# A change to a kernel

A Trainium2 kernel in raw Bass for eight cores. Each change is traced through the code before it is run; then its result is given, and at the end why.

## The inputs

From the reference program:

~~~python
kernel_name = 'mk_seq_postln_d1_jaxref_1024_8d5edd'
~~~

The reference program's inputs, by name, type and shape, before any split over the cores:

~~~text
L0_attn_x: float32 [8, 4096, 1024]
L0_attn_ln1_w: float32 [1024]
L0_attn_ln1_b: float32 [1024]
L0_attn_ln2_w: float32 [1024]
L0_attn_ln2_b: float32 [1024]
L0_attn_time_decay: float32 [1024]
L0_attn_time_first: float32 [1024]
L0_attn_time_mix_k: float32 [1, 1, 1024]
L0_attn_time_mix_v: float32 [1, 1, 1024]
L0_attn_time_mix_r: float32 [1, 1, 1024]
L0_attn_w_key: float32 [1024, 1024]
L0_attn_w_value: float32 [1024, 1024]
L0_attn_w_recept: float32 [1024, 1024]
L0_attn_w_output: float32 [1024, 1024]
L0_attn_f_time_mix_k: float32 [1, 1, 1024]
L0_attn_f_time_mix_r: float32 [1, 1, 1024]
L0_attn_f_w_key: float32 [1024, 4096]
L0_attn_f_w_recept: float32 [1024, 1024]
L0_attn_f_w_value: float32 [4096, 1024]
L0_ffn_w_gate: int32 [3072, 1024]
L0_ffn_w_up: int32 [3072, 1024]
L0_ffn_w_down: int32 [1024, 3072]
~~~

## The kernel

This version passes the check below. Parts that the changes do not touch are left out, as marked.

~~~python
import contextlib
import numpy as np
import concourse.bass as bass
import concourse.mybir as mybir
from concourse.bass_utils import run_bass_kernel_spmd
F32 = mybir.dt.float32
BF16 = mybir.dt.bfloat16
I32 = mybir.dt.int32
AF = mybir.ActivationFunctionType
ALU = mybir.AluOpType
AX = mybir.AxisListType
T, D, FH, HH = 4096, 1024, 4096, 3072
DC = D // 128
FC = FH // 128
HC = HH // 128
S127 = 1.0 / 127.0
EPS = 1e-5
HEAD = 30.0
NA = T // 512
NC = T // 256
NU = NA * DC
PARAMS = ("ln1w", "ln1b", "ln2w", "ln2b", "tdec", "tfir", "tmk", "tmv", "tmr", "ftmk", "ftmr")
def build():
    nc = bass.Bass("TRN2", target_bir_lowering=False)
    stack = contextlib.ExitStack()
    def dram(name, shape, dtype, kind="Internal"):
        return nc.dram_tensor(name, shape, dtype, kind=kind).ap()
    IN = "ExternalInput"
    x_h = dram("x", [T, D], F32, IN)
    wk_h = dram("wk", [D, D], F32, IN)
    wv_h = dram("wv", [D, D], F32, IN)
    wr_h = dram("wr", [D, D], F32, IN)
    wo_h = dram("wo", [D, D], F32, IN)
    fwk_h = dram("fwk", [D, FH], F32, IN)
    fwr_h = dram("fwr", [D, D], F32, IN)
    fwv_h = dram("fwv", [FH, D], F32, IN)
    wg_h = dram("wg", [D, HH], I32, IN)
    wu_h = dram("wu", [D, HH], I32, IN)
    wd_h = dram("wd", [HH, D], I32, IN)
    pp_h = dram("pp", [128, len(PARAMS) * DC], F32, IN)
    out_h = dram("out", [T, D], F32, "ExternalOutput")
    w_d = dram("w_d", [NA, DC, 128, 3, 512], F32)
    y_d = dram("y_d", [NA, 128, DC, 512], BF16)
    x1_tm = dram("x1_tm", [T, D], F32)
# ... lines 45 to 51 stand in the diff
    bank = [ps[:, b, :] for b in range(8)]
    def sem(name):
        return stack.enter_context(nc.semaphore(name))
    def sems(name, n):
        return [sem(f"{name}_{j}") for j in range(n)]
    def f32v(c0, *shape):
        n = int(np.prod(shape))
        ap = sb[:, c0:c0 + n]
        return ap.rearrange("p (a b) -> p a b", a=shape[0]) if len(shape) > 1 else ap
    def bf16v(c0, *shape):
        n = int(np.prod(shape)) // 2
        ap = sb[:, c0:c0 + n].bitcast(BF16)
        if len(shape) == 2:
            return ap.rearrange("p (a b) -> p a b", a=shape[0])
        if len(shape) == 3:
            return ap.rearrange("p (a b c) -> p a b c", a=shape[0], b=shape[1])
        return ap
    ident = f32v(0, 128)
    pp = f32v(128, len(PARAMS), DC)
    P = {p: pp[:, j, :] for j, p in enumerate(PARAMS)}
    wv_, dw, eu, Lw, mhalf = (f32v(216 + 8 * j, 8) for j in range(5))
# ... lines 73 to 78 stand in the diff
    agg = [f32v(464 + 2 * j, 2) for j in range(2)]
    rstd = [f32v(468 + j, 1) for j in range(2)]
    vare = [f32v(470 + j, 1) for j in range(2)]
    Z0 = 488
    wt2 = [f32v(Z0 + 1560 * j, 3, 520) for j in range(2)]
    AB = f32v(Z0 + 3120, 2, 520)
    yb2 = [bf16v(Z0 + 4160 + 256 * j, 512) for j in range(2)]
    stg = [f32v(Z0 + 4672 + 1024 * j, 2, 512) for j in range(3)]
    wo_sb = bf16v(Z0 + 8192, DC, 1024)
    xt4 = [f32v(Z0 + 12288 + 1024 * j, 1024) for j in range(4)]
    yc2 = [bf16v(Z0 + 12288 + 1024 * j, DC, 256) for j in range(2)]
    n2t = [f32v(Z0 + 14336 + 1024 * j, 1024) for j in range(2)]
    fwv_sb = bf16v(Z0, FC, 1024)
    Y0 = Z0 + 16384
    fwk_sb = [bf16v(Y0 + c, DC, 512) for c in (0, 2048, 16384, 18432, 4096, 8192, 6144, 10240)]
    w_sb = {p: [bf16v(Y0 + 4096 + 4096 * j + 2048 * h, DC, 512) for h in range(2)]
            for j, p in enumerate("kvr")}
    fwr_sb = bf16v(Y0 + 12288, DC, 1024)
# ... lines 97 to 103 stand in the diff
    mx = {p: bf16v(X0 + 4104 + 2048 * j, DC, 512) for j, p in enumerate("kvr")}
    stg.append(f32v(X0 + 10248, 2, 512))
    xn2 = f32v(X0, DC, 257)
    x1t = [f32v(X0 + c, 1024) for c in (2056, 3080, 4616)]
    dn2 = [f32v(X0 + 4104 + 256 * j, 256) for j in range(2)]
    rt2 = [f32v(X0 + 5656 + 1024 * j, 1024) for j in range(2)]
    fst = [bf16v(X0 + 7704 + 512 * j, 2, 4, 128) for j in range(4)]
    sfs = [bf16v(X0 + 9752 + 512 * j, 1024) for j in range(2)]
    d2s, dvs, ers = stg[0:2], stg[2:4], [stg[0], stg[2], stg[1], stg[3]]
    ini_pool, ini_par, ini_act = sem("ini_pool"), sem("ini_par"), sem("ini_act")
    w_in = {p: sems("w_" + p, 2) for p in "kv"}
    w_r, w_o, w_fr, w_fk = sem("w_r"), sem("w_o"), sem("w_fr"), sems("w_fk", 8)
    A_x = sems("A_x", 4)
    A_st, A_pl, A_ap = sem("A_st"), sem("A_pl"), sem("A_ap")
    A_tp, A_ev, A_cy = sem("A_tp"), sem("A_ev"), sem("A_cy")
    A_v0, A_p0, A_a0 = (sem("A_" + n) for n in ("v0", "p0", "a0"))
    A_dn, A_mk, A_mv, A_mr = sem("A_dn"), sem("A_mk"), sem("A_mv"), sem("A_mr")
    A_mm = sem("A_mm")
    A_km, A_bm, A_nm, A_d2, A_dv, A_er = (
        sem("A_" + n) for n in ("km", "bm", "nm", "d2", "dv", "er"))
    A_mb, A_f = sem("A_mb"), sem("A_f")
    A_o2, A_ov, A_oe = sems("A_o2", 2), sems("A_ov", 2), sems("A_oe", 4)
    W_ld, W_in, W_sc, W_cp = sems("W_ld", 2), sem("W_in"), sem("W_sc"), sem("W_cp")
    W_nd, W_ln, W_y, W_o = sem("W_nd"), sem("W_ln"), sem("W_y"), sems("W_o", 2)
    C_y, C_x, C_so = sems("C_y", 2), sems("C_x", 3), sems("C_so", 3)
    C_wo, C_x1, C_st, C_pl, C_ap = (sem("C_" + n) for n in ("wo", "x1", "st", "pl", "ap"))
    C_tp, C_ev, C_cy, C_dn, C_mx = (sem("C_" + n) for n in ("tp", "ev", "cy", "dn", "mx"))
    C_mk, C_re, C_fo = sem("C_mk"), sem("C_re"), sems("C_fo", 4)
    C_sv, C_sa = sem("C_sv"), sem("C_sa")
    C_mr, C_sg, C_ro = sem("C_mr"), sem("C_sg"), sems("C_ro", 2)
# ... lines 134 to 137 left out
    def ln_factors(e, st, own, own0):
        e.tensor_scalar(st[:, 4:6], st[:, 0:2], -1.0 / D, None, ALU.mult).then_inc(own, 1)
        e.tensor_scalar(st[:, 8:10], st[:, 2:4], 1.0 / D, None, ALU.mult).then_inc(own, 1)
# ... lines 141 to 152 left out
    def ini_gpsimd(e):
# ... lines 154 to 156 left out
        e.memset(ident, 0.0).then_inc(ini_pool, 1)
# ... lines 158 to 178 left out
    def w_load(e, u):
        if u >= 2:
            e.wait_ge(W_y, u - 1)
        c, p = u // DC, u % DC // 2
        e.wait_ge(A_o2[p % 2], 16 * (2 * c + p // 2 + 1))
        e.wait_ge(A_ov[p % 2], 16 * (2 * c + p // 2 + 1))
        e.wait_ge(A_oe[p], 16 * (c + 1))
        e.dma_start(wt2[u % 2][:, :, 8:520], w_d[u // DC, u % DC]).then_inc(W_ld[u % 2], 16)
    def w_store(e, u):
        e.wait_ge(W_y, u + 1)
        e.dma_start(y_d[u // DC, :, u % DC, :], yb2[u % 2]).then_inc(W_o[u % 2], 16)
    def w_init(e, u):
        c, b = u // DC, u % DC
        if u >= 2:
            e.wait_ge(W_y, u - 1)
        if c == 0:
            e.memset(wt2[u % 2][:, 0:2, 7:8], 0.0).then_inc(W_in, 1)
        else:
            e.wait_ge(A_f, c)
            e.wait_ge(W_cp, u - DC + 1)
            e.tensor_scalar(wt2[u % 2][:, 0:2, 7:8].rearrange("p a b -> p (a b)"), cab[:, b, :],
                            fM[:, c, b:b + 1], None, ALU.mult).then_inc(W_in, 1)
    def w_carry(e, u):
        e.wait_ge(W_sc, 2 * u + 2)
        e.wait_ge(W_in, u + 1)
        e.tensor_copy(cab[:, u % DC, :], AB[:, :, 512:513].rearrange("p a b -> p (a b)")
                      ).then_inc(W_cp, 1)
    def w_scan(e, u):
        w, b = wt2[u % 2], u % DC
        e.wait_ge(W_ld[u % 2], 16 * (u // 2 + 1))
        e.wait_ge(W_in, u + 1)
        if u >= 1:
            e.wait_ge(W_nd, 2 * u)
            e.wait_ge(W_cp, u)
        for a in range(2):
            e.tensor_tensor_scan(AB[:, a, 0:513], dw[:, b:b + 1].to_broadcast([128, 513]),
                                 w[:, a, 7:520], 0.0, ALU.mult, ALU.add).then_inc(W_sc, 1)
    def w_ratio(e, u):
        w, b = wt2[u % 2], u % DC
        e.wait_ge(W_sc, 2 * u + 2)
        e.scalar_tensor_tensor(w[:, 0:2, 8:520], w[:, 0:2, 8:520], eu[:, b:b + 1],
                               AB[:, 0:2, 0:512], ALU.mult, ALU.add).then_inc(W_nd, 1)
        e.wait_ge(W_nd, 2 * u + 1)
        e.scalar_tensor_tensor(w[:, 2, 8:520], w[:, 2, 8:520], 1.0, w[:, 0, 8:520], ALU.add,
                               ALU.mult).then_inc(W_nd, 1)
    def w_recip(e, u):
        w = wt2[u % 2]
        e.wait_ge(W_nd, 2 * u + 2)
        e.activation(w[:, 2, 8:520], w[:, 2, 8:520], AF.Ln).then_inc(W_ln, 1)
        e.wait_ge(W_ln, 2 * u + 1)
        e.activation(w[:, 2, 8:520], w[:, 2, 8:520], AF.Exp, scale=-1.0).then_inc(W_ln, 1)
    def w_y(e, u):
        w = wt2[u % 2]
        e.wait_ge(W_ln, 2 * u + 2)
        e.wait_ge(W_nd, 2 * u + 2)
        if u >= 2:
            e.wait_ge(W_o[u % 2], 16 * (u // 2))
        e.scalar_tensor_tensor(yb2[u % 2], w[:, 1, 8:520], 1.0, w[:, 2, 8:520], ALU.mult,
                               ALU.mult).then_inc(W_y, 1)
# ... lines 238 to 244 stand in the diff
        if i >= 1:
            e.wait_ge(A_tp, 8 * i)
# ... lines 247 to 251 left out
    def a_sync(e):
        a_x_load(e, 0)
        for i in range(NA):
            u = a_unit(i)
            if i == NA - 1:
                e.wait_ge(W_o[0], 16 * 4)
                e.wait_ge(W_o[1], 16 * 4)
                e.wait_ge(A_tp, 8 * NA)
                c_y_load(e, 0)
            for p in range(4):
# ... lines 262 to 265 left out
                if p == 1 and i >= 1:
                    w_store(e, u)
                if p == 2 and 1 <= i < NA - 1:
                    w_load(e, a_unit(i + 1))
                if i == NA - 1:
                    if p == 0:
                        e.wait_ge(A_mr, 64)
                        c_x_load(e, 0)
                        c_x_load(e, 1)
                    elif p == 1:
                        w_load(e, u + 2)
                    elif p == 2:
                        c_y_load(e, 1)
            if i == NA - 1:
                e.wait_ge(A_mm, 24 * i + 14)
                c_x_load(e, 2)
# ... lines 282 to 288 stand in the diff
                    if p == 1 and i == 0:
                        w_load(e, a_unit(1))
                    elif p == 2:
# ... lines 292 to 298 stand in the diff
            e.wait_ge(A_v0, 2 * s + 2)
            ln_rstd(e, s, A_p0, 2 * s)
# ... lines 301 to 303 left out
        for i in range(NA):
# ... lines 305 to 309 left out
            if i >= 1:
                w_carry(e, u)
            if i < NA - 1:
                e.wait_ge(A_mr, 8 * i + 8)
                e.tensor_copy(xn[:, :, 0:1], xn[:, :, 512:513]).then_inc(A_cy, 1)
            if i == NA - 1:
                a_last_gpsimd(e, u)
                continue
            if i >= 1:
                w_carry(e, u + 1)
# ... lines 320 to 322 left out
            elif 3 <= i < 7:
                fwk_load(e, i - 3)
            if i < NA - 1:
                w_init(e, a_unit(i + 1))
                w_init(e, a_unit(i + 1) + 1)
            if i < NA - 2:
                a_factors(e, 2 * (i + 2) - 1)
                a_factors(e, 2 * (i + 2))
    def a_last_gpsimd(e, u):
        n = 24 * (NA - 1)
# ... lines 333 to 338 left out
        w_init(e, u + 2)
        w_carry(e, u + 1)
        c_factors(e, 0)
        a_carry_ln(e, NA - 1)
        e.wait_ge(A_mm, n + 14)
# ... lines 344 to 352 stand in the diff
        e.dma_start(fwk_sb[j], fwk_h.rearrange("(c p) o -> p c o", p=128)[
            :, :, 512 * j:512 * j + 512]).then_inc(w_fk[j], 16)
# ... lines 355 to 369 left out
    def a_tensor(e):
        e.wait_ge(ini_pool, 4)
        for dc in range(DC):
            a_transpose(e, 0, dc)
        for i in range(NA):
            e.wait_ge(A_mk, 8 * i + 8)
            for m in range(2 * DC):
# ... lines 377 to 382 left out
                if i < NA - 1 and m >= 8:
                    a_transpose(e, i + 1, m - 8)
                if i == NA - 1 and m in (3, 7):
                    c_out(e, 0, (m // 4,))
            if i == NA - 1:
# ... lines 388 to 391 left out
            for oc in range(DC):
                a_product(e, i, "r", oc, 24 * i + 16 + oc)
                if i == NA - 1 and oc in (1, 3):
                    c_transpose(e, 0, (2 + oc // 2,))
    def a_transpose(e, i, dc):
# ... lines 397 to 402 left out
        for q in range(4):
            ins = e.transpose(bank[6 + dc % 2][:, q * 128:q * 128 + 128],
                              xt4[q][:, dc * 128:dc * 128 + 128], ident)
        ins.then_inc(A_tp, 1)
    def a_product(e, i, p, oc, n):
# ... lines 408 to 415 left out
        for kc in range(DC):
            ins = e.matmul(bank[n % 6], w_sb[p][oc // 4][:, kc, oc % 4 * 128:oc % 4 * 128 + 128],
                           mx[p][:, kc, :],
                           start=(kc == 0), stop=(kc == DC - 1))
        ins.then_inc(A_mm, 1)
# ... lines 421 to 458 left out
    def a_vector(e):
# ... lines 460 to 472 left out
        for dc in range(DC):
# ... lines 474 to 476 left out
        for dc in range(DC):
            a_mix(e, 0, dc, "v", A_mv)
        for i in range(NA):
            u, w = a_unit(i), i >= 1
            if i == NA - 1:
                a_last_vector(e, u)
                continue
# ... lines 484 to 490 left out
            if w:
                w_y(e, u)
            a_times_v(e, i, 1)
            if w:
                w_scan(e, u + 1)
# ... lines 496 to 498 left out
            if w:
                w_ratio(e, u + 1)
# ... lines 501 to 508 left out
            if w:
                w_y(e, u + 1)
            for dc in range(DC):
                a_mix(e, i + 1, dc, "v", A_mv)
            w_scan(e, a_unit(i + 1))
            w_ratio(e, a_unit(i + 1))
    def a_last_vector(e, u):
        i = NA - 1
        for dc in range(4):
            a_mix(e, i, dc, "r", A_mr)
        a_shift(e, i, 0)
        for dc in range(4, 8):
# ... lines 521 to 523 left out
        w_y(e, u)
        c_x1(e, 0, (0, 1))
        a_times_v(e, i, 1)
        w_scan(e, u + 1)
        c_x1(e, 0, (2, 3))
# ... lines 529 to 546 stand in the diff
        e.wait_ge(A_x[q], 16 * (i + 1))
        if i >= 1:
# ... lines 549 to 563 left out
    def a_evac(e, i, dc):
        e.wait_ge(A_tp, 8 * i + dc + 1)
        e.wait_ge(A_cy, i + 1)
        e.activation(xn[:, dc, 1:513], bank[6 + dc % 2], AF.Identity,
                     bias=P["ln1b"][:, dc:dc + 1], scale=P["ln1w"][:, dc:dc + 1]).then_inc(A_ev, 1)
    def a_exp_k(e, i, oc):
# ... lines 570 to 574 left out
        elif i >= 1:
            e.wait_ge(A_oe[2 * p], 16 * i)
        e.activation(d2s[p % 2][:, oc % 2, :], bank[(24 * i + 4 * p + oc % 2) % 6], AF.Exp,
# ... lines 578 to 585 left out
    def a_scalar(e):
# ... lines 587 to 590 left out
        for dc in range(DC):
# ... lines 592 to 595 left out
        for i in range(NA):
# ... lines 597 to 606 left out
            if i >= 1:
                w_recip(e, u)
# ... lines 609 to 617 left out
            if i < NA - 2:
# ... lines 619 to 621 left out
            for p in range(4):
                a_exp_r(e, i, p)
                if p == 0 and i >= 1:
                    w_recip(e, u + 1)
                if i < NA - 2:
# ... lines 627 to 630 left out
    def a_last_scalar(e, u):
        i = NA - 1
        a_exp_k(e, i, 0)
        a_exp_k(e, i, 1)
        w_recip(e, u)
# ... lines 636 to 641 left out
        w_recip(e, u + 1)
# ... lines 643 to 647 left out
        for dc in range(4):
            c_evac(e, 0, dc)
# ... lines 650 to 662 stand in the diff
        before = sum(h < g for h in ACT_SQ)
        if g in ACT_SQ:
# ... lines 665 to 667 left out
    def t2_bank(i, t):
        return bank[(6 if i == 0 else 4) + t % 2]
    def out_bank(i, q, oh):
        return bank[6 + oh if i == 0 else 6 - 2 * q + oh]
    def c_x_load(e, k):
        if k >= 3:
            e.wait_ge(C_ap, k - 2)
            e.wait_ge(C_so[k % 3], 16 * (k // 3))
        e.dma_start(x1t[k % 3], x_h[128 * k:128 * k + 128, :]).then_inc(C_x[k % 3], 16)
    def c_y_load(e, i):
        if i >= 2:
            e.wait_ge(C_wo, 4 * (i - 1))
        h = 256 * (i % 2)
        e.dma_start(yc2[i % 2], y_d[i // 2, :, :, h:h + 256]).then_inc(C_y[i % 2], 16)
# ... lines 682 to 684 left out
    def c_fk_store(e, i, g):
        n = 8 * i + g
        wait_square(e, n)
# ... lines 688 to 724 stand in the diff
            e.wait_ge(A_ov[j], 16 * 2 * NA)
# ... lines 726 to 752 stand in the diff
                for j in range(3):
                    fwv_load(e, j)
        e.wait_ge(C_wo, 4 * NC)
        for j in range(4, 6):
            fwv_load(e, j)
        e.wait_ge(C_tp, 4 * NC)
        for j in range(6, 8):
            fwv_load(e, j)
    def fwv_load(e, j):
        n = FC // 8
        e.dma_start(fwv_sb[:, n * j:n * j + n, :], fwv_h.rearrange("(c p) o -> p c o", p=128)[
            :, n * j:n * j + n, :]).then_inc(P_w[j], 16)
    def c_factors(e, i):
        e.wait_ge(C_st, 4 * i + 4)
        if i >= 2:
            e.wait_ge(C_ap, 2 * (i - 1))
        ln_factors(e, st2[i % 2], C_pl, 7 * i)
    fkb = [b.rearrange("p (q c t) -> p q c t", q=2, c=2) for b in bank[0:4]]
    def c_tensor(e):
        for i in range(NC):
            if i < NC - 1:
                c_out(e, i + 1)
            e.wait_ge(C_mx, 8 * i + 8)
            for g in range(8):
# ... lines 777 to 781 left out
                else:
                    e.wait_ge(A_er, 4 * NA - 2 + n)
                for j in range(4):
                    for kc in range(DC):
                        ins = e.matmul(fkb[2 * (g % 2) + j // 2][:, :, j % 2, :],
                                       fwk_sb[g][:, kc, j * 128:j * 128 + 128], mk2[i % 2][:, kc, :],
                                       start=(kc == 0), stop=(kc == DC - 1))
                ins.then_inc(C_mk, 1)
                if 3 <= g < 7 and i < NC - 1:
# ... lines 791 to 793 left out
            for q in range(2):
                for oh in range(2):
                    if i == NC - 1:
                        e.wait_ge(C_sg, 4 * (i - 1) + 2 * q + oh + 1)
                    elif q == 0:
                        e.wait_ge(C_x1, 4 * (i + 1) + oh + 1)
                    else:
                        e.wait_ge(C_ev, 8 * (i + 1) + 6 + 2 * oh)
                    for kc in range(DC):
                        ins = e.matmul(bank[6 - 2 * q + oh],
# ... lines 804 to 806 left out
                    ins.then_inc(C_mr, 1)
    def c_out(e, i, tiles=(0, 1)):
        if i == 0 and tiles[0] == 0:
            e.wait_ge(w_o, 16)
            e.wait_ge(A_ev, 8 * NA)
        e.wait_ge(C_y[i % 2], 16 * (i // 2 + 1))
        for q in tiles:
            for oh in range(2):
                if i >= 2:
                    e.wait_ge(C_sg, 4 * (i - 2) + 2 * q + oh + 1)
                elif i == 1 and q == 1:
                    e.wait_ge(A_er, 4 * NA)
                elif i == 1:
                    e.wait_ge(C_ev, 6 + 2 * oh)
                elif q == 1:
                    e.wait_ge(C_x1, oh + 1)
                for kc in range(DC):
                    ins = e.matmul(out_bank(i, q, oh), yc2[i % 2][:, kc, q * 128:q * 128 + 128],
                                   wo_sb[:, kc, oh * 512:oh * 512 + 512], start=(kc == 0),
                                   stop=(kc == DC - 1))
                ins.then_inc(C_wo, 1)
    def c_transpose(e, i, units):
        e.wait_ge(C_ap, 2 * i + 2)
        for t in units:
# ... lines 831 to 834 left out
            for d in range(2):
                dc = 2 * t + d
                for q in range(2):
                    c0 = 256 * d + 128 * q
                    ins = e.transpose(t2_bank(i, t)[:, c0:c0 + 128],
                                      n2t[q][:, dc * 128:dc * 128 + 128], ident)
            ins.then_inc(C_tp, 1)
    def c_x1(e, i, groups=range(4)):
        for g in groups:
            k, oh = 2 * i + g // 2, g % 2
            o = slice(oh * 512, oh * 512 + 512)
            if oh == 0:
                e.wait_ge(C_x[k % 3], 16 * (k // 3 + 1))
            e.wait_ge(C_wo, 4 * i + g + 1)
            e.scalar_tensor_tensor(x1t[k % 3][:, o], out_bank(i, g // 2, oh), 1.0, x1t[k % 3][:, o], ALU.mult,
                                   ALU.add).then_inc(C_x1, 1)
    def c_relu2(e, i, g):
        n = 8 * i + g
        e.wait_ge(C_re, n + 1)
        if n >= 4:
            e.wait_ge(C_fo[n % 4], 16 * (n // 4))
        b = 2 * (g % 2)
        e.scalar_tensor_tensor(fst[n % 4], ps[:, b:b + 2, :].rearrange("p b x -> p (b x)"), 0.0,
                               rt2[n % 2], ALU.max, ALU.mult).then_inc(C_sv, 1)
    def c_mix(e, i, dc):
        n = 8 * i + dc
        e.wait_ge(C_ev, n + 1)
        if n >= 2:
            e.wait_ge(C_mx, n - 1)
        e.scalar_tensor_tensor(dn2[n % 2], xn2[:, dc, 1:257], 1.0, xn2[:, dc, 0:256], ALU.mult,
                               ALU.subtract).then_inc(C_dn, 1)
        if i >= 2 and dc == 0:
            e.wait_ge(C_mk, 8 * (i - 1))
            e.wait_ge(C_mr, 4 * (i - 1))
        e.wait_ge(C_dn, n + 1)
        e.scalar_tensor_tensor(mk2[i % 2][:, dc, :], dn2[n % 2], P["ftmk"][:, dc:dc + 1],
                               xn2[:, dc, 0:256], ALU.mult, ALU.add)
# ... lines 872 to 880 stand in the diff
                c_x1(e, i + 1, (0, 1))
            if w:
                w_ratio(e, v)
            if more:
                c_x1(e, i + 1, (2, 3))
            if w:
                w_scan(e, v + 1)
            c_relu2(e, i, 0)
            if w:
# ... lines 890 to 898 stand in the diff
                    c_relu2(e, i, g)
# ... lines 900 to 911 stand in the diff
        if k == 0:
            e.wait_ge(A_tp, 8 * NA)
        elif k >= 2:
# ... lines 915 to 932 left out
    def c_relu(e, i, g):
        n = 8 * i + g
        e.wait_ge(C_mk, n + 1)
        if n >= 2:
            wait_square(e, n - 2)
        b = 2 * (g % 2)
        e.activation(rt2[n % 2], ps[:, b:b + 2, :].rearrange("p b x -> p (b x)"),
                     AF.Relu).then_inc(C_re, 1)
        if g in ACT_SQ:
            e.wait_ge(C_re, n + 1)
            if n >= 4:
                e.wait_ge(C_fo[n % 4], 16 * (n // 4))
            e.activation(fst[n % 4].rearrange("p a b c -> p (a b c)"), rt2[n % 2],
                         AF.Square).then_inc(C_sa, 1)
        if n >= 2:
            c_fk_store(e, (n - 2) // 8, (n - 2) % 8)
    def c_fr_store(e, i, q):
        r = 256 * i + 128 * q
        e.wait_ge(C_sg, 4 * i + 2 * q + 2)
# ... lines 952 to 981 stand in the diff
                else:
                    e.wait_ge(C_ro[q], 16 * i)
                for oh in range(2):
                    e.wait_ge(C_mr, 4 * i + 2 * q + oh + 1)
                    e.activation(sfs[q][:, oh * 512:oh * 512 + 512], bank[6 - 2 * q + oh],
                                 AF.Sigmoid).then_inc(C_sg, 1)
                if q == 1:
                    c_fr_store(e, i, 0)
# ... lines 990 to 1011 stand in the diff
            for s in range(3):
# ... lines 1013 to 1027 stand in the diff
            e.dma_start(sq[s], x1_tm[r, :]).then_inc(P_s[s], 16)
# ... lines 1029 to 1047 stand in the diff
            ln_rstd(e, s, P_pl, 2 * q)
    def p_tensor(e):
        n = FC // NP
        wait_square(e, 8 * NC - 2)
        wait_square(e, 8 * NC - 1)
        for c in range(NP):
            e.wait_ge(P_w[c], 16)
            for q in range(2):
                if c == 0:
                    e.wait_ge(P_f[q], 16)
                for oh in range(2):
                    for fc in range(n * c, n * c + n):
                        ins = e.matmul(bank[2 * q + oh], fkq[q][:, fc, :],
                                       fwv_sb[:, fc, oh * 512:oh * 512 + 512], start=(fc == 0),
                                       stop=(fc == FC - 1))
                    if c == NP - 1:
# ... lines 1064 to 1078 stand in the diff
            e.wait_ge(P_s[s], 16 * (q // 2) + 16)
            e.scalar_tensor_tensor(sq[s], sq[s], 1.0, y1q[s], ALU.mult, ALU.add).then_inc(P_v, 1)
            e.wait_ge(P_r[s], 16 * (q // 2) + 16)
            e.wait_ge(P_v, 6 * q + 1)
            for oh in range(2):
                o = slice(oh * 512, oh * 512 + 512)
                e.wait_ge(P_mm, 2 * q + oh + 1)
                e.scalar_tensor_tensor(y1q[s][:, o], bank[2 * s + oh], 1.0, sfq[s][:, o], ALU.mult,
                                       ALU.mult).then_inc(P_v, 1)
            e.wait_ge(P_v, 6 * q + 3)
            e.scalar_tensor_tensor(y1q[s], y1q[s], 1.0, sq[s], ALU.mult, ALU.add).then_inc(P_v, 1)
            ln_stats(e, y1q[s], s, P_v, 6 * q + 4)
            e.wait_ge(P_pl, 2 * q + 2)
            e.tensor_scalar(y1q[s], y1q[s], agg[s][:, 0:1], rstd[s], ALU.subtract,
                            ALU.mult).then_inc(P_ap, 1)
# ... lines 1094 to 1102 left out
        e.tensor_tensor(rstd[s], vare[s], mhalf[:, 0:1], ALU.pow).then_inc(own, 1)
    def p_scalar(e):
        for q in range(NQ):
# ... lines 1106 to 1163 stand in the diff
            e.wait_ge(G_v, 4 * q + 4)
            if q >= 2:
                e.wait_ge(G_ap, q - 1)
            ln_rstd(e, s, G_pl, 2 * q)
    def g_tensor(e):
        for i in range(NG + 1):
# ... lines 1170 to 1188 stand in the diff
            if i >= 1:
                if i == 1:
                    e.wait_ge(G_w["d"], 16)
# ... lines 1192 to 1201 stand in the diff
                        ins.then_inc(G_dn, 1)
    def g_scalar(e):
        e.wait_ge(P_mm, 2 * NQ)
        for n in range(12 * NG):
            e.wait_ge(G_gu, 2 * n + 1)
# ... lines 1207 to 1212 stand in the diff
        e.wait_ge(G_sg, n + 1)
        e.scalar_tensor_tensor(hb[i % 2][:, 2 * g:2 * g + 2, :].rearrange("p a b -> p (a b)"),
# ... lines 1215 to 1221 stand in the diff
    def g_vector(e):
        e.wait_ge(P_mm, 2 * NQ)
        e.wait_ge(P_v, 6 * NQ)
        e.wait_ge(P_ap, NQ)
        for i in range(NG + 1):
            if i < NG:
# ... lines 1228 to 1231 left out
                    if g == 0 and i >= 2:
                        g_apply(e, 2 * (i - 2) + 1)
            elif i >= 2:
# ... lines 1235 to 1249 stand in the diff
                        g_apply(e, k)
        g_apply(e, 2 * NG - 1)
# ... lines 1252 to 1303 left out
    for k, src in _IN_MAP.items():
# ... lines 1305 to 1318 left out
~~~

## The check

Each version is built for the chip and then run in the instruction-level simulator with its race detector on. The run must end, and the outputs must be finite and agree with the reference within bounds. A version can fail by a data race, a semaphore race, a deadlock, NaN or inf, wrong values, a read of memory that it has not written, or a refusal by the build. The simulator fills memory that was never written with NaN and refuses most reads of bytes that still belong to an earlier tile. The race detector takes semaphore waits and drains, with what follows from them, as order. Queue order serves between TensorE's matmuls and transposes, except in the row-tile case below; on another engine it does not order a compute instruction's write after an earlier compute instruction's read, whatever the distance. It also counts as data races, when nothing orders them, two engines on one PSUM bank and 32-partition quadrant, reads included; two matmuls from different row tiles of one tiling mode into one bank and quadrant; and two Pool instructions in which different Q7 cores both read or both write the same 16 partitions, the cores being counted from each operand's start partition. A wait on an engine's compute instruction covers its earlier compute instructions. Most reads of SBUF or PSUM bytes last written under another tensor's name are refused, padding included.

## Change 1, to the kernel above

~~~diff
--- before.py
+++ after.py
@@ -45,7 +45,6 @@
     fk2_d = dram("fk2_d", [NC, 128, FC // 2, 2, 256], BF16)
     sfr_tm = dram("sfr_tm", [T, D], BF16)
     y1_tm = dram("y1_tm", [T, D], F32)
-    y1_bf = dram("y1_bf", [T, D], BF16)
     COLS = 52992
     sb = stack.enter_context(nc.sbuf_tensor("arena", [128, COLS], F32))
     ps = stack.enter_context(nc.psum_tensor("psum", [128, 8, 512], F32))
@@ -73,6 +72,7 @@
     st2 = [f32v(256 + 16 * j, 16) for j in range(2)]
     mx2, nB2, nM2 = ([f32v(288 + 16 * a + 8 * j, 8) for j in range(2)] for a in range(3))
     fM = f32v(336, NA, DC)
+    identb = bf16v(336, 128)
     cab = f32v(400, DC, 2)
     nBt, dM = f32v(416, 8), f32v(424, 8)
     bst = [f32v(432 + 16 * j, 12) for j in range(2)]
@@ -97,7 +97,8 @@
     dn = f32v(Y0 + 20480, DC, 512)
     mk2 = [bf16v(Y0 + 20480 + 1024 * j, DC, 256) for j in range(2)]
     mr2 = [bf16v(Y0 + 22528 + 1024 * j, DC, 256) for j in range(2)]
-    wg_sb, wu_sb = bf16v(Y0, DC, 3072), bf16v(Y0 + 12288, DC, 3072)
+    wg_sb = bf16v(Y0, DC, 3072)
+    wu_sb = [bf16v(Y0 + 12288 + 1024 * g, DC, 256) for g in range(12)]
     X0 = Y0 + 24576
     assert X0 + 11544 == COLS
     xn = f32v(X0, DC, 513)
@@ -238,7 +239,9 @@
     def a_unit(i):
         return 2 * (i - 1)
     def c_unit(i):
-        return 16 + 4 * i
+        return 16 if i == 0 else 14 + 4 * i
+    def c_units(i):
+        return 2 if i in (0, 12) else 4 if i < 12 else 0
     def pair_banks(n):
         return ps[:, n % 6:n % 6 + 2, :]
     def a_x_load(e, i):
@@ -282,7 +285,7 @@
             for p in range(4):
                 e.wait_ge(A_er, 4 * i + p + 1)
                 a_store(e, i, p, 2, ers[p]).then_inc(A_oe[p], 16)
-                if p == 1 and i == NA - 1:
+                if p == 0 and i == NA - 1:
                     w_store(e, u + 1)
                     w_load(e, u + 3)
                 if i < NA - 1:
@@ -292,7 +295,6 @@
                         if i >= 1:
                             w_store(e, u + 1)
                         w_load(e, a_unit(i + 1) + 1)
-        w_store(e, 14)
     def a_gpsimd(e):
         a_factors(e, 0)
         for s in range(2):
@@ -344,9 +346,8 @@
         fwk_load(e, 6)
         e.wait_ge(A_mm, n + 16)
         fwk_load(e, 7)
+        w_init(e, u + 3)
         w_carry(e, u + 2)
-        w_init(e, u + 3)
-        w_carry(e, u + 3)
         e.wait_ge(A_mm, n + 24)
         e.dma_start(fwr_sb, fwr_h.rearrange("(c p) o -> p c o", p=128)).then_inc(w_fr, 16)
     def fwk_load(e, j):
@@ -529,18 +530,13 @@
         a_shift(e, i, 2)
         w_ratio(e, u + 1)
         a_times_v(e, i, 2)
-        w_scan(e, u + 2)
         a_shift(e, i, 3)
         w_y(e, u + 1)
         a_times_v(e, i, 3)
+        for dc in range(8):
+            c_mix(e, 0, dc)
+        w_scan(e, u + 2)
         w_ratio(e, u + 2)
-        for dc in range(4):
-            c_mix(e, 0, dc)
-        w_y(e, u + 2)
-        for dc in range(4, 8):
-            c_mix(e, 0, dc)
-        w_scan(e, u + 3)
-        w_ratio(e, u + 3)
     def ln1_tile(i, q):
         return q if i == 0 else 4 * i + q - 2
     def a_sums(e, i, q):
@@ -650,13 +646,12 @@
         a_exp_r(e, i, 0)
         c_evac(e, 0, 4)
         c_evac(e, 0, 5)
-        w_recip(e, u + 2)
         a_exp_r(e, i, 1)
         c_evac(e, 0, 6)
         c_evac(e, 0, 7)
         a_exp_r(e, i, 2)
         a_exp_r(e, i, 3)
-        w_recip(e, u + 3)
+        w_recip(e, u + 2)
     ACT_SQ = (1, 3, 7)
     def wait_square(e, n):
         i, g = n // 8, n % 8
@@ -688,37 +683,37 @@
         e.dma_start(fk2_d[i, :, 2 * g:2 * g + 2, :, :].rearrange("p b q x -> p (b q x)"),
                     fst[n % 4]).then_inc(C_fo[n % 4], 16)
     def c_sync(e):
-        for i in range(NC):
-            v = c_unit(i)
-            if i == 0:
-                w_store(e, v - 1)
-            if v < NU:
-                if i == 0:
-                    w_load(e, v)
-                w_load(e, v + 1)
-            if i < NC - 1:
-                if i == 0:
-                    c_x_load(e, 3)
+        c_x_load(e, 3)
+        v = c_unit(0)
+        for u in (v - 2, v - 1):
+            w_store(e, u)
+            w_load(e, u + 2)
+        c_step_loads(e, 0)
+        for u in (v, v + 1):
+            w_store(e, u)
+            w_load(e, u + 2)
+        for i in range(1, NC):
+            v, w = c_unit(i), c_units(i)
             if i == NC - 1:
                 p_fk_load(e, 0)
                 p_fk_load(e, 1)
-            if v < NU:
-                w_store(e, v)
-                w_load(e, v + 2)
-                w_store(e, v + 1)
-                w_load(e, v + 3)
+            for u in range(v, v + min(w, 2)):
+                w_store(e, u)
+                if u + 2 < NU:
+                    w_load(e, u + 2)
             if i < NC - 2:
-                e.wait_ge(W_o[0], 64 * (i // 2 + 2))
-                e.wait_ge(W_o[1], 64 * (i // 2 + 2))
-                c_y_load(e, i + 2)
-                c_x_load(e, 2 * i + 4)
-                if i < NC - 2:
-                    c_x_load(e, 2 * i + 5)
-            if v < NU:
-                w_store(e, v + 2)
-                if v + 4 < NU:
-                    w_load(e, v + 4)
-                w_store(e, v + 3)
+                c_step_loads(e, i)
+            for u in range(v + 2, v + w):
+                w_store(e, u)
+                if u + 2 < NU:
+                    w_load(e, u + 2)
+    def c_step_loads(e, i):
+        n = 64 * (i // 2 + 2)
+        e.wait_ge(W_o[0], n)
+        e.wait_ge(W_o[1], n)
+        c_y_load(e, i + 2)
+        c_x_load(e, 2 * i + 4)
+        c_x_load(e, 2 * i + 5)
     def wkv_parts_stored(e):
         for j in range(2):
             e.wait_ge(A_o2[j], 16 * 2 * NA)
@@ -726,27 +721,33 @@
         for p in range(4):
             e.wait_ge(A_oe[p], 16 * NA)
     def c_gpsimd(e):
-        wkv_parts_stored(e)
-        fwv_load(e, 3)
         for i in range(NC):
-            v = c_unit(i)
+            v, w = c_unit(i), c_units(i)
             if i < NC - 1:
                 e.wait_ge(C_mx, 8 * i + 8)
                 e.tensor_copy(xn2[:, :, 0:1], xn2[:, :, 256:257]).then_inc(C_cy, 1)
-            if v < NU:
+            if i == 0:
+                c_factors(e, 1)
+                w_carry(e, v - 1)
+                w_init(e, v)
+                w_carry(e, v)
+                w_init(e, v + 1)
+                w_carry(e, v + 1)
+                wkv_parts_stored(e)
+                fwv_load(e, 3)
+                continue
+            if w:
                 w_init(e, v)
                 w_carry(e, v)
                 w_init(e, v + 1)
             if i < NC - 1:
                 c_factors(e, i + 1)
-            if v < NU:
+            if w:
                 w_carry(e, v + 1)
-                w_init(e, v + 2)
-                w_carry(e, v + 2)
-            if v < NU:
-                w_init(e, v + 3)
-                w_carry(e, v + 3)
-            if v == NU:
+            for u in range(v + 2, v + w):
+                w_init(e, u)
+                w_carry(e, u)
+            if i == 13:
                 e.wait_ge(W_y, NU)
                 for s in range(2):
                     e.wait_ge(W_o[s], 16 * NU // 2)
@@ -872,9 +873,10 @@
         e.scalar_tensor_tensor(mr2[i % 2][:, dc, :], dn2[n % 2], P["ftmr"][:, dc:dc + 1],
                                xn2[:, dc, 0:256], ALU.mult, ALU.add).then_inc(C_mx, 1)
     def c_vector(e):
-        w_y(e, c_unit(0) - 1)
-        for i in range(NC):
-            v, more, w = c_unit(i), i < NC - 1, c_unit(i) < NU
+        c_first_vector(e)
+        for i in range(1, NC):
+            v, more, w = c_unit(i), i < NC - 1, c_units(i) > 0
+            w4 = c_units(i) == 4
             if w:
                 w_scan(e, v)
             if more:
@@ -890,9 +892,11 @@
                 w_ratio(e, v + 1)
                 w_y(e, v)
             c_relu2(e, i, 2)
+            if w4:
+                w_scan(e, v + 2)
             if w:
-                w_scan(e, v + 2)
                 w_y(e, v + 1)
+            if w4:
                 w_ratio(e, v + 2)
             for g in range(4, 8):
                 if g < 7:
@@ -900,12 +904,33 @@
                 if more:
                     c_mix(e, i + 1, 2 * g - 8)
                     c_mix(e, i + 1, 2 * g - 7)
-                if g == 5 and w:
+                if g == 5 and w4:
                     w_scan(e, v + 3)
                     w_y(e, v + 2)
                     w_ratio(e, v + 3)
-            if w:
+            if w4:
                 w_y(e, v + 3)
+    def c_first_vector(e):
+        v = c_unit(0)
+        c_x1(e, 1)
+        w_y(e, v - 2)
+        c_relu2(e, 0, 0)
+        w_scan(e, v - 1)
+        w_ratio(e, v - 1)
+        c_relu2(e, 0, 2)
+        w_scan(e, v)
+        w_y(e, v - 1)
+        w_ratio(e, v)
+        for g in range(4, 8):
+            if g < 7:
+                c_relu2(e, 0, g)
+            c_mix(e, 1, 2 * g - 8)
+            c_mix(e, 1, 2 * g - 7)
+            if g == 6:
+                w_y(e, v)
+        w_scan(e, v + 1)
+        w_ratio(e, v + 1)
+        w_y(e, v + 1)
     def c_sums(e, i, q):
         k = 2 * i + q
         e.wait_ge(C_x1, 2 * k + 2)
@@ -952,30 +977,36 @@
         e.dma_start(sfr_tm[r:r + 128, :], sfs[q]).then_inc(C_ro[q], 16)
     def c_scalar(e):
         for i in range(NC):
-            v, more, w = c_unit(i), i < NC - 1, c_unit(i) < NU
+            v, more, w = c_unit(i), i < NC - 1, c_units(i)
             if more:
                 c_sums(e, i + 1, 0)
-            if w:
+            if w and i > 0:
                 w_recip(e, v)
             c_relu(e, i, 0)
             if more:
                 c_sums(e, i + 1, 1)
             c_relu(e, i, 1)
+            c_relu(e, i, 2)
             if more:
                 c_apply(e, i + 1, 0)
                 c_apply(e, i + 1, 1)
-            c_relu(e, i, 2)
-            if w:
+            if i == 0:
+                w_recip(e, v - 1)
+            elif w:
                 w_recip(e, v + 1)
             for g in range(3, 8):
                 c_relu(e, i, g)
                 if g >= 4 and more:
                     c_evac(e, i + 1, 2 * g - 8)
                     c_evac(e, i + 1, 2 * g - 7)
-                if g == 5 and w:
+                if g == 5 and w == 4:
                     w_recip(e, v + 2)
-            if w:
+                if g == 5 and i == 0:
+                    w_recip(e, v)
+            if w == 4:
                 w_recip(e, v + 3)
+            elif i == 0:
+                w_recip(e, v + 1)
             for q in range(2):
                 if i == 0:
                     wkv_parts_stored(e)
@@ -990,22 +1021,26 @@
             c_fr_store(e, i, 1)
         c_fk_store(e, NC - 1, 6)
         c_fk_store(e, NC - 1, 7)
-    fkq = [bf16v(X0 + 2048 * j, FC, 128) for j in range(2)]
+    fkq = [bf16v(c, FC, 128) for c in (X0, X0 + 2048, Y0 + 20480, Y0 + 22528)]
     sq = [f32v(X0 + 4096 + 1024 * j, 1024) for j in range(2)]
     sfq = [bf16v(X0 + 6144 + 512 * j, 1024) for j in range(2)]
     y1q = [f32v(X0 + 7168 + 1024 * j, 1024) for j in range(2)]
-    y1s = [bf16v(X0 + 9216 + 512 * j, 1024) for j in range(2)]
     NP = 8
     P_w = sems("P_w", NP)
-    P_f, P_s, P_r, P_x = (sems("P_" + n, 2) for n in "fsrx")
-    P_mm, P_v, P_pl, P_ap, P_ev = (sem("P_" + n) for n in ("mm", "v", "pl", "ap", "ev"))
-    P_to, P_fo = sems("P_to", 2), sems("P_fo", 2)
-    G_w = {w: sem("G_w" + w) for w in "gud"}
+    P_f = sems("P_f", 4)
+    P_s, P_r, P_x = (sems("P_" + n, 2) for n in "srx")
+    P_mm, P_v, P_pl, P_ap, P_id = (sem("P_" + n) for n in ("mm", "v", "pl", "ap", "id"))
+    P_to = sems("P_to", 2)
+    G_w = {w: sem("G_w" + w) for w in "gd"}
+    G_wu = sems("G_wu", 12)
     NQ = T // 128
     def p_fk_load(e, q):
         i = q // 2
-        if q >= 2:
-            e.wait_ge(P_mm, 2 * (q - 1))
+        if q >= 4:
+            e.wait_ge(P_mm, 2 * (q - 3))
+        elif q >= 2:
+            e.wait_ge(C_mk, 8 * NC)
+            e.wait_ge(C_mr, 4 * NC)
         else:
             e.wait_ge(C_mx, 8 * NC)
             e.wait_ge(C_ap, 2 * NC)
@@ -1013,15 +1048,16 @@
                 e.wait_ge(C_so[s], 16 * ((2 * NC + 2 - s) // 3))
         for j in range(4):
             e.wait_ge(C_fo[j], 16 * (2 * i + 2))
-        e.dma_start(fkq[q % 2].rearrange("p (b c) t -> p b (c t)", c=2), fk2_d[i, :, :, q % 2, :]).then_inc(P_f[q % 2], 16)
+        e.dma_start(fkq[q % 4].rearrange("p (b c) t -> p b (c t)", c=2), fk2_d[i, :, :, q % 2, :]
+                    ).then_inc(P_f[q % 4], 16)
     def p_sync(e):
         for j in range(4):
             e.wait_ge(C_fo[j], 16 * 2 * NC)
         e.wait_ge(C_ro[0], 16 * NC)
         e.wait_ge(C_ro[1], 16 * NC)
         for q in range(NQ):
-            if 2 <= q + 1 < NQ:
-                p_fk_load(e, q + 1)
+            if q >= 1 and q + 3 < NQ:
+                p_fk_load(e, q + 3)
             s, r = q % 2, slice(128 * q, 128 * q + 128)
             if q >= 2:
                 e.wait_ge(P_v, 6 * (q - 1))
@@ -1029,19 +1065,26 @@
             e.dma_start(sfq[s], sfr_tm[r, :]).then_inc(P_r[s], 16)
             if q >= 2:
                 e.wait_ge(P_to[s], 16 * (q // 2))
-                e.wait_ge(P_ev, q - 1)
             e.dma_start(y1q[s], x_h[r, :]).then_inc(P_x[s], 16)
+            if q == 0:
+                p_fk_load(e, 2)
+                p_fk_load(e, 3)
+            if q == 24:
+                g_load_t(e, 0)
+    def g_wu_load(e, g):
+        e.dma_start(wu_sb[g], wu_h.rearrange("(c p) o -> p c o", p=128)[
+            :, :, 256 * g:256 * g + 256]).then_inc(G_wu[g], 16)
     def p_gpsimd(e):
         e.wait_ge(C_mk, 8 * NC)
         e.wait_ge(C_mr, 4 * NC)
         for q in range(NQ):
             s = q % 2
-            if q % 3 == 0 and q < 24:
+            if q % 3 == 0 and q < 12:
                 j = q // 3
-                w, h, p = ((wg_sb, wg_h, "g"), (wu_sb, wu_h, "u"))[j // 4]
-                e.dma_start(w[:, 2 * (j % 4):2 * (j % 4) + 2, :],
-                            h.rearrange("(c p) o -> p c o", p=128)[
-                                :, 2 * (j % 4):2 * (j % 4) + 2, :]).then_inc(G_w[p], 16)
+                e.dma_start(wg_sb[:, 2 * j:2 * j + 2, :], wg_h.rearrange("(c p) o -> p c o", p=128)[
+                    :, 2 * j:2 * j + 2, :]).then_inc(G_w["g"], 16)
+            elif q % 2 == 0 and 12 <= q < 28:
+                g_wu_load(e, (q - 12) // 2)
             e.wait_ge(P_v, 6 * q + 6)
             if q >= 2:
                 e.wait_ge(P_ap, q - 1)
@@ -1064,15 +1107,20 @@
                         ins.then_inc(P_mm, 1)
         for q in range(2, NQ):
             s = q % 2
-            e.wait_ge(P_f[s], 16 * (q // 2) + 16)
+            if q == NQ - 1:
+                e.wait_ge(P_id, 1)
+                for k in range(2):
+                    g_transpose(e, k)
+            e.wait_ge(P_f[q % 4], 16 * (q // 4) + 16)
             for oh in range(2):
                 e.wait_ge(P_v, 6 * (q - 2) + oh + 2)
                 for fc in range(FC):
-                    ins = e.matmul(bank[2 * s + oh], fkq[s][:, fc, :],
+                    ins = e.matmul(bank[2 * s + oh], fkq[q % 4][:, fc, :],
                                    fwv_sb[:, fc, oh * 512:oh * 512 + 512], start=(fc == 0),
                                    stop=(fc == FC - 1))
                 ins.then_inc(P_mm, 1)
     def p_vector(e):
+        e.tensor_copy(identb, ident).then_inc(P_id, 1)
         for q in range(NQ):
             s = q % 2
             e.wait_ge(P_x[s], 16 * (q // 2) + 16)
@@ -1106,58 +1154,79 @@
             s = q % 2
             e.wait_ge(P_ap, q + 1)
             e.dma_start(y1_tm[128 * q:128 * q + 128, :], y1q[s]).then_inc(P_to[s], 16)
-            if q >= 2:
-                e.wait_ge(P_fo[s], 16 * (q // 2))
-            e.activation(y1s[s], y1q[s], AF.Copy).then_inc(P_ev, 1)
-            e.wait_ge(P_ev, q + 1)
-            e.dma_start(y1_bf[128 * q:128 * q + 128, :], y1s[s]).then_inc(P_fo[s], 16)
+            if q == NQ - 2:
+                e.wait_ge(P_mm, 2 * q)
+                for k in range(2):
+                    g_cast(e, k, 0)
+                    g_cast(e, k, 1)
+                for k in range(2):
+                    g_evac(e, k)
     NG = NC
     wd_sb = bf16v(Z0, HC, 1024)
     hb = [bf16v(Z0 + 12288, HC, 256), bf16v(X0 + 2048, HC, 256)]
     sg = [bf16v(Z0 + 15360 + 256 * j, 512) for j in range(3)]
     yf = [bf16v(X0 + 1024 * j, DC, 256) for j in range(2)]
-    yt = [[f32v(X0 + 5120 + 2048 * j + 1024 * q, 1024) for q in range(2)] for j in range(2)]
-    G_y, G_t, G_o = sems("G_y", 2), sems("G_t", 2), sems("G_o", 2)
+    yt = [[f32v(X0 + c + 1024 * q, 1024) for q in range(2)] for c in (9216, 5120, 7168)]
+    yc = [bf16v(c, 512) for c in (X0 + 11264, Z0 + 16128)]
+    yc0 = [bf16v(X0 + 2048 + 256 * j, 512) for j in range(4)]
+    G_t, G_o = sems("G_t", 3), sems("G_o", 3)
+    G_c, G_tp, G_yf = sem("G_c"), sem("G_tp"), sem("G_yf")
     G_gu, G_sg, G_h, G_dn, G_v, G_pl, G_ap = (
         sem("G_" + n) for n in ("gu", "sg", "h", "dn", "v", "pl", "ap"))
-    def g_load_y(e, i):
-        if i >= 2:
-            e.wait_ge(G_gu, 24 * (i - 1))
-        for kc in range(DC):
-            e.dma_start_transpose(yf[i % 2][:, kc, :], y1_bf[256 * i:256 * i + 256,
-                                  kc * 128:kc * 128 + 128]).then_inc(G_y[i % 2], 16)
+    def g_cast(e, k, h):
+        c, q = k // 2, k % 2
+        e.wait_ge(G_t[c % 3], 32 * (c // 3) + 32)
+        if k >= 3:
+            e.wait_ge(G_tp, k)
+        e.activation(yc0[2 * q + h] if c == 0 else yc[h], yt[c % 3][q][:, 512 * h:512 * h + 512],
+                     AF.Copy).then_inc(G_c, 1)
+    def tp_bank(k):
+        return bank[6 if k == 0 else 7].bitcast(BF16)
+    def g_transpose(e, k):
+        if k >= 2:
+            e.wait_ge(G_yf, k)
+        for dc in range(DC):
+            h, j = dc // 4, dc % 4
+            if j == 0:
+                e.wait_ge(G_c, 2 * k + h + 1)
+            src = yc0[2 * k + h] if k < 2 else yc[h]
+            ins = e.transpose(tp_bank(k)[:, 128 * dc:128 * dc + 128],
+                              src[:, 128 * j:128 * j + 128], identb)
+        ins.then_inc(G_tp, 1)
+    def g_evac(e, k):
+        c, q = k // 2, k % 2
+        e.wait_ge(G_tp, k + 1)
+        if c >= 2:
+            e.wait_ge(G_gu, 24 * (c - 1))
+        e.activation(yf[c % 2][:, :, 128 * q:128 * q + 128],
+                     tp_bank(k).rearrange("p (c t) -> p c t", c=DC), AF.Copy).then_inc(G_yf, 1)
     def g_load_t(e, i):
-        if i >= 2:
-            e.wait_ge(G_o[i % 2], 32 * (i // 2))
+        if i >= 3:
+            e.wait_ge(G_o[i % 3], 32 * (i // 3))
         for q in range(2):
             r = 256 * i + 128 * q
-            e.dma_start(yt[i % 2][q], y1_tm[r:r + 128, :]).then_inc(G_t[i % 2], 16)
+            e.dma_start(yt[i % 3][q], y1_tm[r:r + 128, :]).then_inc(G_t[i % 3], 16)
     def g_out(e, i):
         for q in range(2):
             r = 256 * i + 128 * q
             e.wait_ge(G_ap, 2 * i + q + 1)
-            e.dma_start(out_h[r:r + 128, :], yt[i % 2][q]).then_inc(G_o[i % 2], 16)
+            e.dma_start(out_h[r:r + 128, :], yt[i % 3][q]).then_inc(G_o[i % 3], 16)
     def g_sync(e):
-        e.wait_ge(P_fo[0], 16 * 2)
-        e.wait_ge(P_fo[1], 16 * 2)
-        e.wait_ge(P_mm, 2 * (NQ - 1))
-        g_load_y(e, 0)
-        g_load_y(e, 1)
+        e.wait_ge(P_v, 6 * NQ)
+        g_load_t(e, 1)
         for s in range(2):
-            e.wait_ge(P_fo[s], 16 * (NQ // 2))
             e.wait_ge(P_to[s], 16 * (NQ // 2))
-        g_load_t(e, 0)
-        g_load_t(e, 1)
-        for i in range(2, NG + 2):
-            if i < NG:
-                g_load_y(e, i)
-            g_out(e, i - 2)
-            if i < NG:
-                g_load_t(e, i)
-        for s in range(2):
-            e.wait_ge(G_o[s], 32 * (NG // 2))
+        g_load_t(e, 2)
+        for c in range(NG):
+            g_out(e, c)
+            if c + 3 < NG:
+                g_load_t(e, c + 3)
+        for s in range(3):
+            e.wait_ge(G_o[s], 32 * ((NG + 2 - s) // 3))
     def g_gpsimd(e):
         e.wait_ge(P_mm, 2 * NQ)
+        for g in range(8, 12):
+            g_wu_load(e, g)
         e.dma_start(wd_sb, wd_h.rearrange("(c p) o -> p c o", p=128)).then_inc(G_w["d"], 16)
         for q in range(2 * NG):
             s = q % 2
@@ -1170,19 +1239,22 @@
             if i < NG:
                 if i == 0:
                     e.wait_ge(G_w["g"], 16 * 4)
-                    e.wait_ge(G_w["u"], 16 * 4)
                     e.wait_ge(P_v, 6 * NQ)
-                e.wait_ge(G_y[i % 2], 16 * DC * (i // 2 + 1))
+                e.wait_ge(G_yf, 2 * i + 2)
                 for g in range(12):
                     n = 12 * i + g
+                    if g in (8, 11) and i < NG - 1:
+                        g_transpose(e, 2 * i + 2 + g // 11)
                     if n >= 2:
                         e.wait_ge(G_h, n - 1)
                     for w in range(2):
+                        if i == 0 and w == 1:
+                            e.wait_ge(G_wu[g], 16)
                         for j in range(2):
-                            hc = 2 * g + j
                             for kc in range(DC):
+                                wt = (wg_sb[:, kc, 256 * g:256 * g + 256], wu_sb[g][:, kc, :])[w]
                                 ins = e.matmul(bank[2 * (n % 2) + w][:, 256 * j:256 * j + 256],
-                                               (wg_sb, wu_sb)[w][:, kc, hc * 128:hc * 128 + 128],
+                                               wt[:, 128 * j:128 * j + 128],
                                                yf[i % 2][:, kc, :], start=(kc == 0),
                                                stop=(kc == DC - 1))
                         ins.then_inc(G_gu, 1)
@@ -1192,10 +1264,11 @@
                 e.wait_ge(G_h, 12 * i)
                 for q in range(2):
                     for oh in range(2):
-                        if i >= 2:
-                            e.wait_ge(G_v, 8 * (i - 2) + 4 * q + oh + 1)
+                        d = 4 * (i - 1) + 2 * q + oh
+                        if d >= 3:
+                            e.wait_ge(G_v, 4 * ((d - 3) // 2) + (d - 3) % 2 + 1)
                         for hc in range(HC):
-                            ins = e.matmul(bank[4 + 2 * q + oh],
+                            ins = e.matmul(bank[4 + d % 3],
                                            hb[(i - 1) % 2][:, hc, q * 128:q * 128 + 128],
                                            wd_sb[:, hc, oh * 512:oh * 512 + 512], start=(hc == 0),
                                            stop=(hc == HC - 1))
@@ -1207,6 +1280,14 @@
             if n >= 3:
                 e.wait_ge(G_h, n - 2)
             e.activation(sg[n % 3], bank[2 * (n % 2)], AF.Silu, scale=S127).then_inc(G_sg, 1)
+            i, g = n // 12, n % 12
+            if i < NG - 1:
+                if g in (8, 11):
+                    g_evac(e, 2 * i + 2 + g // 11)
+                if g in (5, 6):
+                    g_cast(e, 2 * i + 2, g - 5)
+                if g in (8, 9):
+                    g_cast(e, 2 * i + 3, g - 8)
     def g_h(e, n):
         i, g = n // 12, n % 12
         e.wait_ge(G_gu, 2 * n + 2)
@@ -1215,7 +1296,7 @@
                                bank[2 * (n % 2) + 1], 1.0, sg[n % 3], ALU.mult,
                                ALU.mult).then_inc(G_h, 1)
     def g_apply(e, k):
-        y = yt[(k // 2) % 2][k % 2]
+        y = yt[(k // 2) % 3][k % 2]
         e.wait_ge(G_pl, 2 * k + 2)
         e.tensor_scalar(y, y, agg[k % 2][:, 0:1], rstd[k % 2], ALU.subtract,
                         ALU.mult).then_inc(G_ap, 1)
@@ -1235,15 +1316,15 @@
                 g_apply(e, 2 * (i - 2) + 1)
             if i >= 1:
                 c = i - 1
-                e.wait_ge(G_t[c % 2], 32 * (c // 2) + 32)
+                e.wait_ge(G_t[c % 3], 32 * (c // 3) + 32)
                 for q in range(2):
-                    k, y = 2 * c + q, yt[c % 2][q]
+                    k, y = 2 * c + q, yt[c % 3][q]
                     if k >= 2:
                         e.wait_ge(G_ap, k - 1)
                     for oh in range(2):
                         o = slice(oh * 512, oh * 512 + 512)
                         e.wait_ge(G_dn, 2 * k + oh + 1)
-                        e.scalar_tensor_tensor(y[:, o], bank[4 + 2 * q + oh], S127 * S127, y[:, o],
+                        e.scalar_tensor_tensor(y[:, o], bank[4 + (2 * k + oh) % 3], S127 * S127, y[:, o],
                                                ALU.mult, ALU.add).then_inc(G_v, 1)
                     ln_stats(e, y, q, G_v, 4 * k + 2)
                     if q == 0:
~~~

### Trace

1. The hunks, in order.
- `y1_bf` is dropped.
- `identb` is placed at arena columns 336..400, over `fM`.
- `wu_sb` becomes twelve 1024-column blocks from Y0+12288.
- `c_unit`/`c_units` renumber the WKV units.
- `a_sync` moves unit 13's store and unit 15's load, and drops the store of 14.
- `a_last_gpsimd`, `a_last_vector` and `a_last_scalar` shift units 14 and 15.
- `c_sync`, `c_gpsimd`, `c_vector` and `c_scalar` follow the new numbering.
- `fkq` grows to four slots.
- The P phase loses `y1s` and gains `g_load_t(0)` and early casts.
- The DMA transposes become PE transposes in banks 6 and 7.
- `yt` is tripled, and down-product banks rotate over 4, 5, 6.

2. Unit numbering. `c_unit(0)`=16 with 2 units gives 16, 17. Step 1 has 18..21, step 2 has 22..25, step 11 has 58..61, step 12 has 62, 63. Every unit falls once. In `c_sync` units 14, 15 are stored and 16, 17 loaded. After `c_step_loads(0)` units 16, 17 are stored and 18, 19 loaded, and each later store of u loads u+2 while u+2 < 64. No load is missing.

3. Does `c_step_loads` ask for stores not yet issued? `n = 64 * (i // 2 + 2)`. For i=0, 128 is eight stores per parity, units 0..15: issued. For i=2, 192 needs 0..23: units 22, 23 are stored just before. For i=12, 512 needs 0..63: units 62, 63 are stored just before. Steps 1 and 13 ask for what is already there. The counts close.

4. Could the end of phase A lock up? Vector now runs `c_mix(0, 0..7)` before `w_scan(14)`. Those mixes wait on `C_ev`, and Act's evacuations precede `w_recip(14)`, now last. Pool: `w_init(15)` waits `W_y` 14, which is `w_y(u + 1)`, before the mixes. `w_carry(14)` waits `W_sc` 30, and the `fwr_sb` load follows. `c_factors(0)`, on which the apply and transpose chain rests, sits earlier on Pool. There is no cycle. `w_carry(14)` writes `cab[:, 6]`, read by `w_init(14)`; its wait `W_in` 15 orders that pair. In `a_sync`, `w_store(13)` at p=0 needs only `w_y(13)`, whose `w_recip` precedes `a_exp_r(0)`.

5. Step 0 of phase C by hand.
- Vector: `c_x1(1)`, `w_y(14)` (`W_o[0]` 112, unit 12, stored in `a_sync`), relu2 0, scan and ratio 15, relu2 2, scan 16.
- Scan 16 needs `W_cp` 16, Pool's `w_carry(15)`; `W_in` 17, from `w_init(16)` after `W_y` 15; and load 16, also after `W_y` 15. `w_y(14)` has given that.
- `w_y(15)` needs Act's `w_recip(15)`, after `c_apply(1)`, which needs `c_factors(1)`; Pool now issues that before the carries.
- `c_relu(0, 2)` before the applies needs the square of n=0, which is relu2 0, already earlier on Vector. PE reaches `c_transpose` only after g=3.
- `w_recip(16)` at g=5 follows `w_ratio(16)`; `w_y(16)` at g=6 follows it. Unit 17 needs load 17 after `W_y` 16 and store 15 for `W_o[1]` 128.
All are satisfied.

6. A middle step, i=2, v=22: `w_scan(24)` needs `w_init(24)` (`W_y` 23, from `w_y(22)`) and `w_carry(23)`, after `c_factors(3)`. `c_factors(3)` needs sums that Act makes before `c_apply`. `w_y(23)` then needs `w_recip(23)`, on Act after the applies. No loop appears. Step 12 skips the w4 parts in all three engines alike.

7. Pool loads `fwv` parts 0..2 at i==13 over `AB`, which `w_carry(63)` reads in step 12. `W_y` 64 covers Vector. For Pool's own read, `c_factors(14)` lies between; the internal waits of `ln_factors` are in left-out lines, which are not guessed at. The unchanged form had the same shape, with the carry before `c_factors(13)`. Nothing printed shows a fault, so this stays a small residual.

8. `identb` over `fM`: the last reader is `w_init(63)` on Pool, incrementing `W_in` to 64. Vector's `w_scan(63)` waits `W_in` 64, and `p_vector` comes later on that engine. Ordered. Size: 128 bf16 is 64 columns, ending at 400 where `cab` begins.

9. `fkq[2]`, `fkq[3]` cover Y0+20480..24576, formerly `mk2`, `mr2`; the loads wait `C_mk` 128 and `C_mr` 64, PE's last reads. For q=4 the wait is `P_mm` 2, tile 0; for q=31 it is 56, tile 27. `P_f[q % 4]` at 16·(q//4)+16 matches, with one load in flight per semaphore. `wu_sb[8..11]` share those bytes and load after `P_mm` 64. Blocks 0..7 load at q=12..26 even, over `fwr_sb` and `fwk_sb`, after `C_mk`/`C_mr`. Four `wg` loads at q=0, 3, 6, 9 give 64.

10. Early casts. `g_load_t(0)` at q=24 follows `P_to[0]` 192 and, from q=23, `P_to[1]` 176, so rows 0..255 have landed. X0+9216..11264 is clear of `y1q`, and its old `fst`/`sfs` readers are closed by `C_fo`/`C_ro`. At q=30 Act waits `P_mm` 60, tiles 0..29, so `fkq[0]` (q=28) and `fkq[1]` (q=29) are dead before `yc0` and `yf[0]` overwrite them. PE at q=31 waits `P_id` and `G_c` 4; Act's evacuations wait `G_tp`. Act's casts do not need tile 31, so no cycle.

11. Are the transposes legal? bf16 in, bf16 out, contiguous 128-element runs, 8×128 = 1024 bf16, exactly one 2 KiB bank. The Trainium skill's PSUM page says a 2-byte transpose writes pairs as words and clears the bank's bits; unit step and even runs land correctly, and bank 7 holds no open group. Bank 6's k=0 is drained before PE passes `G_yf` 2, ahead of d=2.

12. G steady state, i=0: casts of k=2 after n=5, 6; PE transposes at g=8 (`G_c` 6); Act evacuates, then casts k=3 (`G_tp` 3) at 8, 9; PE transposes at g=11 (`G_c` 8, `G_yf` 3); Act evacuates. Stage 1 waits `G_yf` 4. For c=2 the evacuation waits `G_gu` 24, freeing `yf[0]`. `yc[1]` at Z0+16128 is past `sg` and written after `P_mm` 64; `yc[0]` ends at X0+11520, below 11544.

13. Down banks: d=3 waits `G_v` 1, d=4 waits 2, d=5 waits 5. Vector reads `4 + (2 * k + oh) % 3`, the same d. Two of each tile's four `G_v` are the halves, so counts agree.

14. `yt`: chunk 3 needs `G_o[0]` 32, chunk 0's output. Its second apply is issued at stage 2, g=0, before Act's cast of chunk 3 at stage 2, g=5. Vector overwrites `yt[c]` only after `G_dn`, downstream of the casts. Chunk 1 waits `P_v` 192, clearing `sq[1]` and `sfq`; chunk 2 waits full `P_to`. Final waits 6, 5, 5 outputs match 16 chunks.

15. Weighing: no fault was followed to its end. The riskiest new access is Act's `yc0`/`yf[0]` write into live `fkq` space, closed by `e.wait_ge(P_mm, 2 * q)`. The residual is hidden lines around `c_factors`. The forecast is a pass.

Verdict before the run: it passes the check (chance of passing: 85 in 100).

### Result

The version passed the check. It also gave the right result on a Trainium2 chip.

## Why change 1 passed

A near version failed with a data race:

~~~text
PsumBankConflict: PSUM bank conflict (core 0): Activation READ(psum) and the earlier PE WRITE(psum) both use PSUM bank 6, partitions 0-31, and nothing orders them: the earlier instruction is PE instruction #9160 and engine Activation is only synchronized with PE instructions through #9156.
Prior Instruction I-12723 :  PE Matmult out=[dt.bfloat16@psum_set+7040:[[8192, 128], [1, 128]]] in=[dt.bfloat16@arena_set+672:[[105984, 128], [1, 128]], dt.bfloat16@arena_set+87888:[[105984, 128], [1, 128]]] start_tensor_calc=True stop_tensor_calc=True is_transpose=True tile_size=(128, 128) tile_position=(0, 0)  update:S[G_tp]++1
[cut]
~~~

From that version to this one (the hunks that bear on the fault; 2 others are left out):

~~~diff
--- before.py
+++ after.py
@@ -1110,6 +1110,6 @@
             if q == NQ - 1:
                 e.wait_ge(P_id, 1)
-                for m in range(4):
-                    g_transpose(e, m)
+                for k in range(2):
+                    g_transpose(e, k)
             e.wait_ge(P_f[q % 4], 16 * (q // 4) + 16)
             for oh in range(2):
@@ -1157,8 +1157,9 @@
             if q == NQ - 2:
                 e.wait_ge(P_mm, 2 * q)
-                for m in range(4):
-                    g_cast(e, m)
-                for m in range(4):
-                    g_evac(e, m)
+                for k in range(2):
+                    g_cast(e, k, 0)
+                    g_cast(e, k, 1)
+                for k in range(2):
+                    g_evac(e, k)
     NG = NC
     wd_sb = bf16v(Z0, HC, 1024)
@@ -1173,31 +1174,31 @@
     G_gu, G_sg, G_h, G_dn, G_v, G_pl, G_ap = (
         sem("G_" + n) for n in ("gu", "sg", "h", "dn", "v", "pl", "ap"))
-    def half(m):
-        return m // 4, (m // 2) % 2, m % 2
-    def g_cast(e, m):
-        c, q, h = half(m)
+    def g_cast(e, k, h):
+        c, q = k // 2, k % 2
         e.wait_ge(G_t[c % 3], 32 * (c // 3) + 32)
-        if m >= 6:
-            e.wait_ge(G_tp, m - 1)
-        dst = yc0[m] if m < 4 else yc[m % 2]
-        e.activation(dst, yt[c % 3][q][:, 512 * h:512 * h + 512], AF.Copy).then_inc(G_c, 1)
-    def tp_bank(m):
-        b = bank[6 + m // 2] if m < 4 else bank[7]
-        return b.bitcast(BF16)[:, 512 * (m % 2):512 * (m % 2) + 512]
-    def g_transpose(e, m):
-        e.wait_ge(G_c, m + 1)
-        if m >= 4:
-            e.wait_ge(G_yf, m - 1)
-        src = yc0[m] if m < 4 else yc[m % 2]
-        for j in range(4):
-            ins = e.transpose(tp_bank(m)[:, 128 * j:128 * j + 128], src[:, 128 * j:128 * j + 128], identb)
+        if k >= 3:
+            e.wait_ge(G_tp, k)
+        e.activation(yc0[2 * q + h] if c == 0 else yc[h], yt[c % 3][q][:, 512 * h:512 * h + 512],
+                     AF.Copy).then_inc(G_c, 1)
+    def tp_bank(k):
+        return bank[6 if k == 0 else 7].bitcast(BF16)
+    def g_transpose(e, k):
+        if k >= 2:
+            e.wait_ge(G_yf, k)
+        for dc in range(DC):
+            h, j = dc // 4, dc % 4
+            if j == 0:
+                e.wait_ge(G_c, 2 * k + h + 1)
+            src = yc0[2 * k + h] if k < 2 else yc[h]
+            ins = e.transpose(tp_bank(k)[:, 128 * dc:128 * dc + 128],
+                              src[:, 128 * j:128 * j + 128], identb)
         ins.then_inc(G_tp, 1)
-    def g_evac(e, m):
-        c, q, h = half(m)
-        e.wait_ge(G_tp, m + 1)
+    def g_evac(e, k):
+        c, q = k // 2, k % 2
+        e.wait_ge(G_tp, k + 1)
         if c >= 2:
             e.wait_ge(G_gu, 24 * (c - 1))
-        e.activation(yf[c % 2][:, 4 * h:4 * h + 4, 128 * q:128 * q + 128],
-                     tp_bank(m).rearrange("p (c t) -> p c t", c=4), AF.Copy).then_inc(G_yf, 1)
+        e.activation(yf[c % 2][:, :, 128 * q:128 * q + 128],
+                     tp_bank(k).rearrange("p (c t) -> p c t", c=DC), AF.Copy).then_inc(G_yf, 1)
     def g_load_t(e, i):
         if i >= 3:
~~~

The easiest break is PSUM bank sharing between PE's transposes and Act's evacuations. `bank[6 if k == 0 else 7]` gives each early tile a whole bank. `ins.then_inc(G_tp, 1)` fires once per tile, after all eight transposes, and `e.wait_ge(G_tp, k + 1)` precedes the read. So Act reads bank 6 only after its last write, while k=1 goes to bank 7. Later tiles all use bank 7; `e.wait_ge(G_yf, k)` holds PE until the previous tile is evacuated.

The near version used half tiles: `bank[6 + m // 2]` put m=0 and m=1 both in bank 6, each with its own `G_tp`. The message's write at `psum_set+7040` is 896 bf16 elements into bank 6 (6144 is its start): 512 + 384, so m=1, j=3. Its source matches `yc0[1]`, j=3. #9160 comes four after #9156 and carries m=1's `G_tp` increment, for which m=1's evacuation would have waited; so the read is the evacuation of m=0, after a wait for m=0 alone. The rule, in the message and in the Trainium skill's PSUM page, goes by bank and quadrant; disjoint columns do not help. The near version's steady state, `e.wait_ge(G_yf, m - 1)` with halves of bank 7, may allow a like overlap; its call sites are not printed and it was not tested.

The trace in hindsight. The forecast was right. Steps 11 and 12 carried it: bank 6 drained before `d=2`, and the cast, transpose, evacuation order in bank 7. Step 11 did not ask whether Act's evacuation of k=0 could meet PE's transposes of k=1, the danger the near version shows; its bank facts answer it, since those are banks 6 and 7. Step 15 ranked the `fkq` overwrite first instead. Step 7 rested on left-out lines in `ln_factors`; the pass settles that doubt for the simulator.

To carry over. When a PE result is split into pieces that another engine reads as each finishes, check that the piece being read and the piece still being written lie in different PSUM banks or 32-partition quadrants, or that waits order the read against every write to the shared bank and quadrant.
